# Packing the low-order product of the short fifth contraction block into spare partitions of its high-order operands in the split-precision Wl matmul

A Trainium2 kernel in raw Bass, reviewed for correctness before it was run.

## The reference

~~~python
import numpy as np
import jax
import jax.numpy as jnp
def _softmax(x, axis=-1):
    return jax.nn.softmax(x, axis=axis)
def _gelu(x):
    return jax.nn.gelu(x, approximate=True)
def _silu(x):
    return jax.nn.silu(x)
def _sigmoid(x):
    return jax.nn.sigmoid(x)
def _layernorm(x, axis=-1, eps=1e-05):
    m = jnp.mean(x, axis=axis, keepdims=True)
    v = jnp.var(x, axis=axis, keepdims=True)
    return (x - m) / jnp.sqrt(v + eps)
def _scatter_add(tgt, idx, src, axis=0):
    return tgt.at[idx].add(src)
def _segment_sum(src, seg, n):
    return jax.ops.segment_sum(src, seg, n)
kernel_name = 'mk_dlrm_tower_d1_rec_r8_df1f7a'
def setup_inputs(seed: int=0):
    np.random.seed(seed)
    _w = jnp.asarray
    def _rec_inputs():
        import jax
        import jax.numpy as jnp
        _tk = jax.random.key(seed)
        ids = jnp.stack([jax.random.randint(jax.random.fold_in(_tk, 200 + f), (2048,), 0, v, jnp.int32) for f, v in enumerate([12500, 1250, 125000, 1250, 1000, 12500, 1000, 12500, 125000, 1000, 1250, 1000, 1250, 1000, 1000, 12500, 125000, 12500, 12500, 1000, 1000, 12500, 1000, 1000, 1000, 12500])], axis=1)
        tbl_0 = 0.05 * jax.random.normal(jax.random.fold_in(_tk, 500 + 0), (12500, 64), jnp.float32)
        tbl_1 = 0.05 * jax.random.normal(jax.random.fold_in(_tk, 500 + 1), (1250, 64), jnp.float32)
        tbl_2 = 0.05 * jax.random.normal(jax.random.fold_in(_tk, 500 + 2), (125000, 64), jnp.float32)
        tbl_3 = 0.05 * jax.random.normal(jax.random.fold_in(_tk, 500 + 3), (1250, 64), jnp.float32)
        tbl_4 = 0.05 * jax.random.normal(jax.random.fold_in(_tk, 500 + 4), (1000, 64), jnp.float32)
        tbl_5 = 0.05 * jax.random.normal(jax.random.fold_in(_tk, 500 + 5), (12500, 64), jnp.float32)
        tbl_6 = 0.05 * jax.random.normal(jax.random.fold_in(_tk, 500 + 6), (1000, 64), jnp.float32)
        tbl_7 = 0.05 * jax.random.normal(jax.random.fold_in(_tk, 500 + 7), (12500, 64), jnp.float32)
        tbl_8 = 0.05 * jax.random.normal(jax.random.fold_in(_tk, 500 + 8), (125000, 64), jnp.float32)
        tbl_9 = 0.05 * jax.random.normal(jax.random.fold_in(_tk, 500 + 9), (1000, 64), jnp.float32)
        tbl_10 = 0.05 * jax.random.normal(jax.random.fold_in(_tk, 500 + 10), (1250, 64), jnp.float32)
        tbl_11 = 0.05 * jax.random.normal(jax.random.fold_in(_tk, 500 + 11), (1000, 64), jnp.float32)
        tbl_12 = 0.05 * jax.random.normal(jax.random.fold_in(_tk, 500 + 12), (1250, 64), jnp.float32)
        tbl_13 = 0.05 * jax.random.normal(jax.random.fold_in(_tk, 500 + 13), (1000, 64), jnp.float32)
        tbl_14 = 0.05 * jax.random.normal(jax.random.fold_in(_tk, 500 + 14), (1000, 64), jnp.float32)
        tbl_15 = 0.05 * jax.random.normal(jax.random.fold_in(_tk, 500 + 15), (12500, 64), jnp.float32)
        tbl_16 = 0.05 * jax.random.normal(jax.random.fold_in(_tk, 500 + 16), (125000, 64), jnp.float32)
        tbl_17 = 0.05 * jax.random.normal(jax.random.fold_in(_tk, 500 + 17), (12500, 64), jnp.float32)
        tbl_18 = 0.05 * jax.random.normal(jax.random.fold_in(_tk, 500 + 18), (12500, 64), jnp.float32)
        tbl_19 = 0.05 * jax.random.normal(jax.random.fold_in(_tk, 500 + 19), (1000, 64), jnp.float32)
        tbl_20 = 0.05 * jax.random.normal(jax.random.fold_in(_tk, 500 + 20), (1000, 64), jnp.float32)
        tbl_21 = 0.05 * jax.random.normal(jax.random.fold_in(_tk, 500 + 21), (12500, 64), jnp.float32)
        tbl_22 = 0.05 * jax.random.normal(jax.random.fold_in(_tk, 500 + 22), (1000, 64), jnp.float32)
        tbl_23 = 0.05 * jax.random.normal(jax.random.fold_in(_tk, 500 + 23), (1000, 64), jnp.float32)
        tbl_24 = 0.05 * jax.random.normal(jax.random.fold_in(_tk, 500 + 24), (1000, 64), jnp.float32)
        tbl_25 = 0.05 * jax.random.normal(jax.random.fold_in(_tk, 500 + 25), (12500, 64), jnp.float32)
        _rk = jax.random.fold_in(_tk, 7)
        r_dense_t = 7.22013e-05 + 1.00017 * jax.random.normal(jax.random.fold_in(_rk, 101), (2048, 256), jnp.float32)
        W_top1 = 0.0360844 * jax.random.normal(jax.random.fold_in(_tk, 801), (768, 512), jnp.float32)
        W_top2 = 0.0441942 * jax.random.normal(jax.random.fold_in(_tk, 802), (512, 256), jnp.float32)
        W_top3 = 0.0625 * jax.random.normal(jax.random.fold_in(_tk, 803), (256, 1), jnp.float32)
        b_top1 = jnp.zeros((512,), jnp.float32)
        b_top2 = jnp.zeros((256,), jnp.float32)
        return (r_dense_t, ids, tbl_0, tbl_1, tbl_2, tbl_3, tbl_4, tbl_5, tbl_6, tbl_7, tbl_8, tbl_9, tbl_10, tbl_11, tbl_12, tbl_13, tbl_14, tbl_15, tbl_16, tbl_17, tbl_18, tbl_19, tbl_20, tbl_21, tbl_22, tbl_23, tbl_24, tbl_25, W_top1, b_top1, W_top2, b_top2, W_top3)
    r_dense_t, ids, tbl_0, tbl_1, tbl_2, tbl_3, tbl_4, tbl_5, tbl_6, tbl_7, tbl_8, tbl_9, tbl_10, tbl_11, tbl_12, tbl_13, tbl_14, tbl_15, tbl_16, tbl_17, tbl_18, tbl_19, tbl_20, tbl_21, tbl_22, tbl_23, tbl_24, tbl_25, W_top1, b_top1, W_top2, b_top2, W_top3 = _rec_inputs()
    def _L0_rec_setup():
        import jax, jax.numpy as jnp
        import numpy as np
        EPS = 1e-05
        NI = 33
        TRIL_I, TRIL_J = np.tril_indices(NI, k=-1)
        def layer_norm(x, g, b):
            m = jnp.mean(x, axis=-1, keepdims=True)
            v = jnp.mean(jnp.square(x - m), axis=-1, keepdims=True)
            return (x - m) * jax.lax.rsqrt(v + EPS) * g + b
        key = jax.random.key(seed)
        ks = jax.random.split(key, 8)
        B, D_DENSE, N_SP, D_SP = (4096, 256, 26, 64)
        E, PROJ, MAXD, NFLAT = (128, 32, 512, 528)
        dense_t = jax.random.normal(ks[0], (B, D_DENSE), dtype=jnp.float32)
        sparse_t = jax.random.normal(ks[1], (B, N_SP, D_SP), dtype=jnp.float32)
        Wd = jax.random.normal(ks[2], (E, D_DENSE), dtype=jnp.float32) / np.sqrt(D_DENSE)
        Ws = jax.random.normal(ks[3], (E, D_SP), dtype=jnp.float32) / np.sqrt(D_SP)
        Wsi = jax.random.normal(ks[4], (PROJ, N_SP), dtype=jnp.float32) / np.sqrt(N_SP)
        Wl = jax.random.normal(ks[5], (MAXD, NFLAT), dtype=jnp.float32) / np.sqrt(NFLAT)
        gd = jnp.ones((E,), jnp.float32)
        bd = jnp.zeros((E,), jnp.float32)
        gs = jnp.ones((E,), jnp.float32)
        bs = jnp.zeros((E,), jnp.float32)
        gsi = jnp.ones((PROJ,), jnp.float32)
        bsi = jnp.zeros((PROJ,), jnp.float32)
        gl = jnp.ones((MAXD,), jnp.float32)
        bl = jnp.zeros((MAXD,), jnp.float32)
        return {'dense_t': dense_t, 'sparse_t': sparse_t, 'Wd': Wd, 'gd': gd, 'bd': bd, 'Ws': Ws, 'gs': gs, 'bs': bs, 'Wsi': Wsi, 'gsi': gsi, 'bsi': bsi, 'Wl': Wl, 'gl': gl, 'bl': bl, 'dims_in_use': 384}
    _L0_rec_all = _L0_rec_setup()
    _L0_rec_in = {k: v for k, v in _L0_rec_all.items() if k in ('Wd', 'gd', 'bd', 'Ws', 'gs', 'bs', 'Wsi', 'gsi', 'bsi', 'Wl', 'gl', 'bl')}
    del _L0_rec_all
    return {'r_dense_t': r_dense_t, 'ids': ids, 'tbl_0': tbl_0, 'tbl_1': tbl_1, 'tbl_2': tbl_2, 'tbl_3': tbl_3, 'tbl_4': tbl_4, 'tbl_5': tbl_5, 'tbl_6': tbl_6, 'tbl_7': tbl_7, 'tbl_8': tbl_8, 'tbl_9': tbl_9, 'tbl_10': tbl_10, 'tbl_11': tbl_11, 'tbl_12': tbl_12, 'tbl_13': tbl_13, 'tbl_14': tbl_14, 'tbl_15': tbl_15, 'tbl_16': tbl_16, 'tbl_17': tbl_17, 'tbl_18': tbl_18, 'tbl_19': tbl_19, 'tbl_20': tbl_20, 'tbl_21': tbl_21, 'tbl_22': tbl_22, 'tbl_23': tbl_23, 'tbl_24': tbl_24, 'tbl_25': tbl_25, 'W_top1': W_top1, 'b_top1': b_top1, 'W_top2': W_top2, 'b_top2': b_top2, 'W_top3': W_top3, 'L0_rec_Wd': _L0_rec_in['Wd'], 'L0_rec_gd': _L0_rec_in['gd'], 'L0_rec_bd': _L0_rec_in['bd'], 'L0_rec_Ws': _L0_rec_in['Ws'], 'L0_rec_gs': _L0_rec_in['gs'], 'L0_rec_bs': _L0_rec_in['bs'], 'L0_rec_Wsi': _L0_rec_in['Wsi'], 'L0_rec_gsi': _L0_rec_in['gsi'], 'L0_rec_bsi': _L0_rec_in['bsi'], 'L0_rec_Wl': _L0_rec_in['Wl'], 'L0_rec_gl': _L0_rec_in['gl'], 'L0_rec_bl': _L0_rec_in['bl']}
def reference(r_dense_t, ids, tbl_0, tbl_1, tbl_2, tbl_3, tbl_4, tbl_5, tbl_6, tbl_7, tbl_8, tbl_9, tbl_10, tbl_11, tbl_12, tbl_13, tbl_14, tbl_15, tbl_16, tbl_17, tbl_18, tbl_19, tbl_20, tbl_21, tbl_22, tbl_23, tbl_24, tbl_25, W_top1, b_top1, W_top2, b_top2, W_top3, L0_rec_Wd, L0_rec_gd, L0_rec_bd, L0_rec_Ws, L0_rec_gs, L0_rec_bs, L0_rec_Wsi, L0_rec_gsi, L0_rec_bsi, L0_rec_Wl, L0_rec_gl, L0_rec_bl):
    import jax
    import jax.numpy as jnp
    def _L0_rec_ref(dense_t, sparse_t, Wd, gd, bd, Ws, gs, bs, Wsi, gsi, bsi, Wl, gl, bl, dims_in_use):
        import jax, jax.numpy as jnp
        import numpy as np
        EPS = 1e-05
        NI = 33
        TRIL_I, TRIL_J = np.tril_indices(NI, k=-1)
        def layer_norm(x, g, b):
            m = jnp.mean(x, axis=-1, keepdims=True)
            v = jnp.mean(jnp.square(x - m), axis=-1, keepdims=True)
            return (x - m) * jax.lax.rsqrt(v + EPS) * g + b
        x = layer_norm(dense_t @ Wd.T, gd, bd)
        y = layer_norm(jnp.einsum('bnd,ed->bne', sparse_t, Ws), gs, bs)
        y = jnp.einsum('bne,pn->bep', y, Wsi)
        y = layer_norm(y, gsi, bsi)
        y = jnp.swapaxes(y, 1, 2)
        T = jnp.concatenate([x[:, None, :], y], axis=1)
        Z = jnp.einsum('bnd,bmd->bnm', T, T)
        Zflat = Z[:, TRIL_I, TRIL_J]
        out = layer_norm(Zflat @ Wl.T, gl, bl)
        maxd = out.shape[-1]
        mask = (jnp.arange(maxd) < dims_in_use).astype(out.dtype)
        return out * mask
    e = jnp.stack([tbl_0[ids[:, 0]], tbl_1[ids[:, 1]], tbl_2[ids[:, 2]], tbl_3[ids[:, 3]], tbl_4[ids[:, 4]], tbl_5[ids[:, 5]], tbl_6[ids[:, 6]], tbl_7[ids[:, 7]], tbl_8[ids[:, 8]], tbl_9[ids[:, 9]], tbl_10[ids[:, 10]], tbl_11[ids[:, 11]], tbl_12[ids[:, 12]], tbl_13[ids[:, 13]], tbl_14[ids[:, 14]], tbl_15[ids[:, 15]], tbl_16[ids[:, 16]], tbl_17[ids[:, 17]], tbl_18[ids[:, 18]], tbl_19[ids[:, 19]], tbl_20[ids[:, 20]], tbl_21[ids[:, 21]], tbl_22[ids[:, 22]], tbl_23[ids[:, 23]], tbl_24[ids[:, 24]], tbl_25[ids[:, 25]]], axis=1)
    z = _L0_rec_ref(r_dense_t, e, L0_rec_Wd, L0_rec_gd, L0_rec_bd, L0_rec_Ws, L0_rec_gs, L0_rec_bs, L0_rec_Wsi, L0_rec_gsi, L0_rec_bsi, L0_rec_Wl, L0_rec_gl, L0_rec_bl, 384)
    z = z.reshape(z.shape[0], -1)
    h = jnp.concatenate([z, r_dense_t], axis=1)
    h = jnp.maximum(h @ W_top1 + b_top1, 0.0)
    h = jnp.maximum(h @ W_top2 + b_top2, 0.0)
    y = h @ W_top3
    return y
_drawn_inputs = setup_inputs
def setup_inputs(seed=0):
    import zlib
    import numpy as np
    out = dict(_drawn_inputs(seed))
    spreads = {'b_top1': (0.0, 0.1),
     'b_top2': (0.0, 0.1),
     'L0_rec_gd': (1.0, 0.6),
     'L0_rec_bd': (0.0, 0.8),
     'L0_rec_gs': (1.0, 0.6),
     'L0_rec_bs': (0.0, 0.1),
     'L0_rec_gsi': (1.0, 0.2),
     'L0_rec_bsi': (0.0, 0.1),
     'L0_rec_gl': (1.0, 0.2),
     'L0_rec_bl': (0.0, 0.1)}
    factors = {}
    for name, (base, spread) in spreads.items():
        noise = np.random.default_rng([zlib.crc32(name.encode()), seed]).standard_normal(out[name].shape)
        drawn = base * np.exp(spread * noise) if base else spread * noise
        out[name] = jnp.asarray(drawn.astype(out[name].dtype))
    for name, factor in factors.items():
        out[name] = (out[name] * factor).astype(out[name].dtype)
    return out
~~~

## The kernel before

This version passed the check below.

Parts that the change does not touch are left out, as marked.

~~~python
import numpy as np
import concourse.bass as bass
from concourse import mybir
from contextlib import ExitStack
VOCABS = [12500, 1250, 125000, 1250, 1000, 12500, 1000, 12500, 125000, 1000, 1250, 1000, 1250,
          1000, 1000, 12500, 125000, 12500, 12500, 1000, 1000, 12500, 1000, 1000, 1000, 12500]
B, NS, D, E, P, KD = 2048, 26, 64, 128, 32, 256
OUT_LN, DIMS, H1, H2 = 512, 384, 512, 256
TB = 128
NT = B // TB
J = 4
G = TB // J
CH = 4
GC = G // CH
JN = J * NS
JP = J * P
W34 = P + 2
TW = J * W34
NPAIR = NS // 2
EPS = 1e-5
N_EXT = P + 2
K4 = N_EXT + P // 2
WL_EARLY = 9
def pair_blocks():
    blocks = [[(p, q) for p in range(16, 24) for q in range(16)],
              [(p, q) for p in range(24, 32) for q in range(16)],
              [(16 * s + 8 + r, 16 * s + c) for s in range(2) for r in range(8) for c in range(8)],
              [(8 * s + 4 + r, 8 * s + c) for s in range(4) for r in range(4) for c in range(4)]
              + [(4 * s + 2 + r, 4 * s + c) for s in range(8) for r in range(2) for c in range(2)]
              + [(2 * s + 1, 2 * s) for s in range(16)] + [(p, -1) for p in range(16)],
              [None] * N_EXT + [(p, -1) for p in range(16, 32)]]
    return blocks
def build(nc, ids, tables, dT, WdT, gd, bd, Ws, gs, bs, WsiT, gsi, bsi, WlT, glc, blc,
          W1, b1c, W2, b2c, W3c, selT, sel, isx, y_out, e_dram, z_dram):
    fp32 = mybir.dt.float32
    fp32r = mybir.dt.float32r
    i32 = mybir.dt.int32
    ALU = mybir.AluOpType
    ACT = mybir.ActivationFunctionType
    X = mybir.AxisListType.X
    ctx = ExitStack()
    with ctx:
        def sb(name, shape, dt=fp32):
            return ctx.enter_context(nc.sbuf_tensor(name, shape, dt))
        def ps(name, shape):
            return ctx.enter_context(nc.psum_tensor(name, shape, fp32))
        def sem(name):
            return ctx.enter_context(nc.semaphore(name))
# ... lines 49 to 63 left out
        wdsum = sb("wdsum", [128, 2])
        wl = sb("wl", [128, 5, OUT_LN])
        wl_hi = sb("wl_hi", [128, 5, OUT_LN], fp32r)
        wl_lo = sb("wl_lo", [128, 5, OUT_LN], fp32r)
        selT_sb = sb("selT_sb", [2 * P, 5 * 128])
        sel_sb = sb("sel_sb", [128, 2, 5, P])
# ... lines 70 to 72 left out
        pg = sb("pg", [128, 4, 5])
        dext = sb("dext", [128, 5, K4])
        dtmp = sb("dtmp", [128, 5, P])
        vecs = sb("vecs", [128, 4])
# ... lines 77 to 88 left out
        sx_all = sb("sx_all", [TB, NT])
        idx_all = sb("idx_all", [TB, NT, NS], i32)
        idx = [sb(f"idx{v}", [TB, NS], i32) for v in range(2)]
        e_sb = [sb(f"e_sb{v}", [TB, NS * D]) for v in range(2)]
        eT = sb("eT", [128, NPAIR, TB])
        ege = sb("ege", [TB, NS, D])
        var1 = sb("var1", [TB, NS])
        sd1 = sb("sd1", [TB, NS])
        rstd1 = sb("rstd1", [TB, NS])
        es_sb = sb("es_sb", [TB, NS, D])
        en_sb = [sb(f"en_sb{v}", [JN, G, D]) for v in range(2)]
        m0_hi, m1_hi, m0_lo, m1_lo = (sb(name, [128, 512], fp32r) for name in ("m0_hi", "m1_hi", "m0_lo", "m1_lo"))
        lhs0_hi, lhs1_hi, lhs0_lo, lhs1_lo = (sb(name, [128, E], fp32r)
                                              for name in ("lhs0_hi", "lhs1_hi", "lhs0_lo", "lhs1_lo"))
        m1_rows = sb("m1_rows", [D, 128])
        sq = sb("sq", [E, 2, 512])
        ssq = sb("ssq", [E, 2, 16])
        sd2 = sb("sd2", [E, 2, 16])
        rstd2 = sb("rstd2", [E, 2, 16])
        T = sb("T", [E, G, TW])
        zs = [sb(f"zs{v}", [JP, G, W34]) for v in range(2)]
        zb = [sb(f"zb{v}", [TB, P, W34]) for v in range(2)]
        cz = sb("cz", [TB, 5 * 128])
        xt_hi = sb("xt_hi", [128, 5, TB], fp32r)
        xt_lo = sb("xt_lo", [128, 5, TB], fp32r)
        bn6 = sb("bn6", [TB, 6])
        mv = sb("mv", [TB, 2])
        sd3 = sb("sd3", [TB, 1])
        rstd3 = sb("rstd3", [TB, 1])
        z_sb = sb("z_sb", [TB, DIMS])
        hT = sb("hT", [128, 3, 2, TB])
        h1T = sb("h1T", [128, 4, 2 * TB])
        h2T = sb("h2T", [128, 2, 2 * TB])
        y_sb = sb("y_sb", [1, B])
        xsq = sq[:, :, :].rearrange("b h (a e) -> b h a e", e=E)
        xr = h1T[:, :, :].rearrange("b (h a) e -> b h (a e)", h=2).rearrange("b h (a e) -> b h a e", e=E)
        pA = ps("pA", [128, 2, 512])
        pM = ps("pM", [128, 512])
        pY = ps("pY", [128, 2, 512])
        pZ = ps("pZ", [128, 4, 256])
        pW = ps("pW", [128, 512])
        w_early = sem("w_early")
        w_dense = sem("w_dense")
        w_pairs = sem("w_pairs")
        w_late = sem("w_late")
        dt_in = [sem(f"dt_in{h}") for h in range(2)]
        ids_in = sem("ids_in")
        consts_ready = sem("consts_ready")
        prep_dve = sem("prep_dve")
# ... lines 138 to 183 left out
        xt_ready = sem("xt_ready")
        xt_rest = sem("xt_rest")
        out_full = sem("out_full")
        bn_ready = sem("bn_ready")
# ... lines 188 to 220 left out
        def rects(v, size):
            base = zb[v][:, 0:1, 0:1]
            free = [[2 * size * (W34 + 1), P // (2 * size)]] + ([[W34, size], [1, size]] if size > 1 else [])
            return bass.AP(tensor=base.tensor, offset=base.offset + size * W34, ap=[base.ap[0]] + free)
        early_dmas = [
# ... lines 226 to 241 left out
        W_EARLY, W_DENSE, W_PAIRS, W_LATE = (16 * len(dmas) for dmas in (early_dmas, dense_dmas, pairs_dmas, late_dmas))
        XC = B // 512
# ... lines 244 to 312 left out
        def _(pool):
# ... lines 314 to 324 left out
            def gather(i, v):
# ... lines 326 to 337 left out
                for n in range(NS):
                    pool.indirect_dma_start(
                        out=e_sb[v][:, n * D:(n + 1) * D], out_offset=None, in_=tables[n],
                        in_offset=bass.IndirectOffsetOnAxis(ap=idx[v][:, n:n + 1], axis=0))\
                        .then_inc(first_rows[v][n // 8] if is_tile(i, 0) else gathered[v], 16)
            for i in (0, 1):
                gather(i, 0)
# ... lines 345 to 349 left out
        def _(pe):
# ... lines 351 to 353 left out
            pe.wait_ge(prep_pool, 5)
            mm(pW[:, 0:D], avg[:, :], ws[:, :], start=True, stop=True).then_inc(prep_pe, 1)
            pe.wait_ge(prep_dve, 1)
            mm(pM[:, 0:128], ones[0:JN, :], mixw[:, :, :].rearrange("k j p -> k (j p)"), start=True, stop=True)\
# ... lines 358 to 388 left out
            def late():
                pe.wait_ge(x_out, XC)
                for t in range(NT):
                    last = mm(pW[:, t:t + 1], x_all[:, TB * t:TB * (t + 1)], ones[:, 0:1], start=True, stop=True)
                last.then_inc(late_pe, 1)
                pe.wait_ge(w_late, W_LATE)
                pe.wait_ge(late_dve, 2)
                for k in range(5):
                    rows = 128 if k < 4 else K4
                    last = mm(pZ[0:K4, 0:2, :], dext[0:rows, k, :], wl[0:rows, k, :], start=(k == 0), stop=(k == 4))
                last.then_inc(late_pe, 1)
            def tile(i, u):
# ... lines 401 to 403 left out
                def z_fill(c, f):
                    tz, c1 = (t, c - 1) if c else (t - 1, CH - 1)
                    if not exists(tz):
                        return
# ... lines 408 to 412 left out
                    for a in range(4):
                        g = GC * c1 + 2 * a + f
                        last = mm(pZ[:, a, 0:TW], T[:, g, 0:JP], T[:, g, :], start=True, stop=True)
                    last.then_inc(z_full, 1)
                def ln1_transpose(s, w, si, q):
# ... lines 418 to 423 left out
                    if q < 2:
                        if later(4 * s):
                            pe.wait_ge(ege_ready, 4 * s)
                        else:
                            pe.wait_ge(x_scaled, XC)
                            pe.wait_ge(prep_dve, 4)
                        if later(s - 2):
                            pe.wait_ge(xt_rest, s - 2)
                    else:
                        pe.wait_ge(et_ready, 4 * s + q - 1)
                    for a in range(4 * q, min(4 * q + 4, NPAIR)):
                        last = nc.tensor.transpose(pA[:, q % 2, 128 * (a - 4 * q):128 * (a - 4 * q + 1)],
                                                   e_sb[w][:, 128 * a:128 * (a + 1)], ident[:, :])
                    last.then_inc(tr_full, 1)
                def ln1_gram(q):
                    if not exists(s):
                        return
                    if q < 2:
                        pe.wait_ge(et_ready, 4 * s + q + 3)
                    else:
                        pe.wait_ge(ege_ready, 4 * s + q - 1)
                    for a in range(4 * q, min(4 * q + 4, NPAIR)):
                        last = mm(pA[:, q % 2, 128 * (a - 4 * q):128 * (a - 4 * q + 1)], eT[:, a, :], gram[:, :],
                                  start=True, stop=True)
                    last.then_inc(gram_full, 1)
# ... lines 449 to 455 left out
                def mix(t, n, c, w, ti):
# ... lines 457 to 464 left out
                    for k in range(4):
                        g = GC * c + 2 * k
                        last = mm(pM[:, 128 * k:128 * (k + 1)], en_sb[w][:, g:g + 2, :],
                                  mixw[:, :, :], start=True, stop=True)
                    last.then_inc(mix_full, 1)
                def project(c):
# ... lines 471 to 474 left out
                    for h in range(2):
                        if later(2 * n + h - 1):
                            pe.wait_ge(t_ready, 2 * n + h - 1)
                        if h == 0:
                            rows, terms = D + 1, ((lhs0_hi, m0_hi), (lhs0_lo, m0_hi), (lhs0_hi, m0_lo))
                        else:
                            rows, terms = 128, ((lhs1_hi, m1_hi), (lhs1_lo, m1_hi), (lhs1_hi, m1_lo))
                        for a, (weights, m) in enumerate(terms):
                            if a == 2:
                                pe.wait_ge(m_rest, 2 * n + h + 1)
                            last = mm(pY[:, h, :], weights[0:rows, :], m[0:rows, :], start=(a == 0), stop=(a == 2))
                        last.then_inc(y_full, 1)
                def pairs():
                    if not exists(t - 1):
                        return
                    pe.wait_ge(cz_dve, 7 * t)
                    pe.wait_ge(cz_act, 2 * t)
                    if exists(s):
                        pe.wait_ge(ege_ready, 4 * (s + 1))
                    if u == 1 and exists(t - 3):
                        pe.wait_ge(h1_ready, 4 * (i - 1) + 3)
                    if u == 0 and exists(t - 4):
                        pe.wait_ge(h2_ready, 2 * (i - 1))
                    for k in range(5):
                        last = nc.tensor.transpose(pA[:, k // 4, 128 * (k % 4):128 * (k % 4 + 1)],
                                                   cz[:, 128 * k:128 * (k + 1)], ident[:, :])
                    last.then_inc(pair_full, 1)
                def wl_product(part):
                    if not exists(t - 1):
                        return
                    if part[0] == 0:
                        pe.wait_ge(xt_ready, t)
                        if is_tile(t, 1):
                            pe.wait_ge(wl_split, 3)
                        if u == 1 and exists(t - 3):
                            pe.wait_ge(h1_ready, 4 * (i - 1) + 3)
                        elif u == 0 and exists(t - 4):
                            pe.wait_ge(y_ready, i - 1)
                        elif exists(t - 2):
                            pe.wait_ge(hT_ready, 3 * (t - 1))
                    if part[-1] == 14:
                        pe.wait_ge(xt_rest, t)
                    for a in part:
                        k, rows = a % 5, 128 if a % 5 < 4 else K4
                        x, w = ((xt_hi, wl_hi), (xt_hi, wl_lo), (xt_lo, wl_hi))[a // 5]
                        last = mm(pW[:, :], x[0:rows, k, :], w[0:rows, k, :], start=(a == 0), stop=(a == 14))
                    if part[-1] == 14:
                        last.then_inc(out_full, 1)
                def z_transpose():
                    if not exists(t - 2):
                        return
                    pe.wait_ge(z_ready, t - 1)
                    if u == 0 and exists(t - 4):
                        pe.wait_ge(h1_ready, 4 * (i - 1))
                    for k in range(3):
                        last = nc.tensor.transpose(pW[:, 128 * k:128 * (k + 1)], z_sb[:, 128 * k:128 * (k + 1)],
                                                   ident[:, :])
                    last.then_inc(zt_full, 1)
                def mlp_first(m):
                    t0 = t - 3 if u == 1 else t - 4
                    if u != (m < 3) or not exists(t0) or is_tile(t0, NT - 2):
                        return
                    if m == 0:
                        pe.wait_ge(hT_ready, 3 * (t - 1))
                    elif m < 3:
                        if exists(s):
                            pe.wait_ge(ege_ready, 4 * (s + 1))
                    elif exists(t - 2):
                        pe.wait_ge(z_ready, t - 1)
                    else:
                        pe.wait_ge(h1_ready, 4 * (i - 2) + 1)
                    for k in range(5):
                        rhs = hT[:, k, :, :] if k < 3 else dt_all[:, k - 3, bass.ds(TB * t0, 2 * TB)]
                        last = mm(first_bank(m), w1[:, k, 128 * m:128 * (m + 1)], rhs,
                                  start=(k == 0), stop=(k == 4))
                    last.then_inc(h1_full, 1)
                def last_first(part):
                    pe.wait_ge(hT_ready, 3 * (NT - 1))
                    pe.wait_ge(t_ready, 8 * NT)
                    pe.wait_ge(zs_ready, 16 * J * NT)
                    for m in part:
                        for k in (3, 4):
                            mm(last_bank(m), w1[:, k, 128 * m:128 * (m + 1)], dt_all[:, k - 3, TB * (NT - 2):B],
                               start=(k == 3), stop=False)
                        for k in range(3):
                            mm(last_bank(m)[:, 0:TB], w1[:, k, 128 * m:128 * (m + 1)], hT[:, k, 0, :],
                               start=False, stop=False)
                def last_rest():
                    pe.wait_ge(hT_ready, 3 * NT)
                    for m in range(4):
                        for k in range(3):
                            last = mm(last_bank(m)[:, TB:2 * TB], w1[:, k, 128 * m:128 * (m + 1)], hT[:, k, 1, :],
                                      start=False, stop=(k == 2))
                        last.then_inc(h1_full, 1)
                def mlp_second(m, part):
                    if not (u == 0 and exists(t - 4)):
                        return
                    pe.wait_ge(h1_ready, 4 * (i - 1))
                    if exists(s):
                        pe.wait_ge(ege_ready, 4 * (s + 1))
                    for k in part:
                        last = mm(pA[:, m, 0:2 * TB], w2[:, k, 128 * m:128 * (m + 1)], h1T[:, k, :],
                                  start=(k == 0), stop=(k == 3))
                    if 3 in part:
                        last.then_inc(h2_full, 1)
                def mlp_third():
# ... lines 581 to 585 left out
                    for k in range(2):
                        last = mm(pW[0:1, 0:256], w3[:, k:k + 1], h2T[:, k, :], start=(k == 0), stop=(k == 1))
                    last.then_inc(top_full, 1)
                if is_tile(t, -1):
                    ln1_first(0, 0)
                if is_tile(t, 0):
                    mix(0, 0, 0, 0, 0)
                for c in range(CH):
                    n = 4 * t + c
                    z_fill(c, 0)
                    if c == 3:
                        pairs()
                    project(c)
                    if c == 0 and is_tile(t, 0):
                        mix(0, 1, 1, 0, 0)
                        ln1_first(1, 1)
                    elif c == 0 and later(t + 1):
                        ln1_gram(0)
                        ln1_gram(1)
                    if c == 1 and is_tile(t, NT + 1):
                        last_rest()
                    if c == 1:
                        mlp_first(0)
                        mlp_first(3)
                    if c == 2:
                        mlp_second(0, (2, 3))
                    if c == 3:
                        mlp_third()
                        if u == 1:
                            wl_product(range(WL_EARLY))
                        if later(t + 1):
                            ln1_transpose(t + 2, u, i + 1, 0)
                            ln1_transpose(t + 2, u, i + 1, 1)
                        if u == 0:
                            wl_product(range(WL_EARLY))
                    if c < 3 and not (c == 0 and is_tile(t, 0)):
                        mix(t, n + 1, c + 1, u, i)
                    if c == 3 and not is_tile(s, 0):
                        mix(s, n + 1, 0, v, i + u)
                    z_fill(c, 1)
                    if c == 0 and later(t):
                        ln1_gram(2)
                        ln1_gram(3)
                    if c == 0 and u == 1:
                        z_transpose()
                    if c == 1:
                        if u == 0:
                            z_transpose()
                        mlp_first(1)
                        mlp_second(0, (0, 1))
                    if c == 2:
                        mlp_first(2)
                        mlp_second(1, (0, 1, 2, 3))
                        if is_tile(t, NT):
                            last_first((0,))
                    if c == 3:
                        wl_product(range(WL_EARLY, 15))
                        if is_tile(t, NT):
                            last_first((1, 2, 3))
                        if later(t + 1):
                            ln1_transpose(t + 2, u, i + 1, 2)
                            ln1_transpose(t + 2, u, i + 1, 3)
            tiles(pe, tile, late)
        @block.scalar
        def _(act):
            def copy(out, in_, **k):
                return nc.scalar.activation(out, in_, ACT.Copy, **k)
            act.wait_ge(w_dense, W_DENSE)
            act.wait_ge(consts_ready, 2)
            for c in range(XC + 1):
                if c < XC:
                    act.wait_ge(x_raw, c + 1)
                    if c >= 2:
                        act.wait_ge(x_ssq, c - 1)
                    nc.scalar.activation(xsq[:, c % 2, :, :].rearrange("b a e -> b (a e)"), x_bank(c), ACT.Square)\
                        .then_inc(x_sq, 1)
                    act.wait_ge(x_ssq, c + 1)
                    nc.scalar.activation(xsd[:, 4 * c:4 * c + 4], xss[:, 4 * c:4 * c + 4], ACT.Sqrt,
                                         bias=eps[:, 0:1], scale=1.0 / E).then_inc(x_sd, 1)
                if c >= 1:
                    act.wait_ge(x_tr, c)
                    nc.scalar.activation(x_all[:, 512 * (c - 1):512 * c], xt_bank(c - 1)[:, :], ACT.Identity,
                                         bias=vecs[:, 1:2], scale=vecs[:, 0:1]).then_inc(x_out, 1)
            def tile(i, u):
# ... lines 670 to 672 left out
                def z_copy(c, f):
                    tz, c1, w = (t, c - 1, u) if c else (t - 1, CH - 1, v)
                    if not exists(tz):
                        return
# ... lines 677 to 684 left out
                def ln1_copy(s, q):
# ... lines 686 to 690 left out
                    a, n = 4 * q, min(4, NPAIR - 4 * q)
                    copy(eT[:, a:a + n, :], pA[:, q % 2, 0:128 * n]).then_inc(et_ready, 1)
                def ln1_sqrt():
                    if not exists(s):
# ... lines 695 to 713 left out
                def z_features():
# ... lines 715 to 719 left out
                    for k in range(3):
                        nc.scalar.activation(hT[:, k, u, :], pW[:, 128 * k:128 * (k + 1)], ACT.Identity,
                                             bias=bl_sb[:, k:k + 1], scale=gl_sb[:, k:k + 1]).then_inc(hT_ready, 1)
                def ln3_sqrt(t):
# ... lines 724 to 727 left out
                def relu_first(m):
                    if not is_tile(t, NT + 1) and u != (m < 3) or not exists(t - 3 if u == 1 else t - 4):
                        return
                    act.wait_ge(h1_full, 4 * (i - 1) + m + 1 if u == 1 else 4 * (i - 1))
                    if m == 0 and later(2 * (i - 1)):
                        act.wait_ge(h2_full, 2 * (i - 1))
                    bank = last_bank(m) if is_tile(t, NT + 1) else first_bank(m)
                    nc.scalar.activation(h1T[:, m, :], bank, ACT.Relu,
                                         bias=b1[:, m:m + 1]).then_inc(h1_ready, 1)
                def relu_second(m):
# ... lines 738 to 740 left out
                    if m == 0 and later(i - 2):
                        act.wait_ge(top_full, i - 2)
                    nc.scalar.activation(h2T[:, m, :], pA[:, m, 0:2 * TB], ACT.Relu,
                                         bias=b2[:, m:m + 1]).then_inc(h2_ready, 1)
                if is_tile(t, -1):
# ... lines 746 to 750 left out
                for c in range(CH):
                    n = 4 * t + c
                    if c == 3 and exists(t - 1):
# ... lines 754 to 756 left out
                        copy(xt_hi[:, :, :].rearrange("p k b -> p (k b)"),
                             pA[:, :, :].rearrange("p h b -> p (h b)")[:, 0:5 * TB]).then_inc(xt_ready, 1)
                    early = c == 2 and u == 1
                    if early:
# ... lines 761 to 769 left out
                    if c == 3 and u == 0 and exists(t - 4):
                        act.wait_ge(top_full, i - 1)
                        copy(y_sb[:, bass.ds(TB * (t - 4), 2 * TB)], pW[0:1, 0:256]).then_inc(y_ready, 1)
                    if exists(t):
                        for h in range(2):
# ... lines 775 to 835 left out
        def _(dve):
            V = nc.vector
            chain = [0]
            def link(ins):
                chain[0] += 1
                ins.then_inc(consts_chain, 1)
                dve.wait_ge(consts_chain, chain[0])
            V.memset(lhs1[0:D, :], 0.0)
# ... lines 844 to 856 left out
            for j in range(J):
                ins = V.tensor_scalar(mixw[:, j, :], wsi4[:, :], blockmask[:, j:j + 1], None, ALU.mult)
            ins.then_inc(prep_dve, 1)
            dve.wait_ge(prep_pe, 1)
            V.tensor_tensor(wsc2[:, 0, :], ws[:, :], pW[:, 0:D], ALU.subtract)
# ... lines 862 to 884 left out
            V.tensor_tensor(m0_lo[D:D + 1, :].rearrange(by_group, c=128), bias_row,
                            m0_hi[D:D + 1, :].rearrange(by_group, c=128), ALU.subtract)
            V.tensor_tensor(m1_lo[0:D, :].rearrange(by_group, c=128), upper_rows,
                            m1_hi[0:D, :].rearrange(by_group, c=128), ALU.subtract)
            V.tensor_tensor(lhs0_lo[0:D + 1, :], lhs0[0:D + 1, :], lhs0_hi[0:D + 1, :], ALU.subtract)
            V.tensor_tensor(lhs1_lo[:, :], lhs1[:, :], lhs1_hi[:, :], ALU.subtract).then_inc(prep_dve, 1)
            for c in range(XC):
                dve.wait_ge(x_sq, c + 1)
# ... lines 893 to 902 left out
            V.tensor_scalar(gb[:, 0:4:2], gb[:, 0:4:2], float(P) ** 0.5, None, ALU.mult).then_inc(late_dve, 1)
            link(V.memset(dext[:, :, :], 0.0))
            V.memset(cz[:, 512 + P + 1:512 + P + 2], 1.0)
            dve.wait_ge(late_pe, 1)
            link(V.tensor_copy(pv[:, :, :], pM[:, 0:20].rearrange("p (k a) -> p k a", a=4)))
            gp, bp, gq, bq = (pv[:, :, a] for a in range(4))
            V.tensor_tensor(pg[:, 3, :], gq, isx_sb[:, :], ALU.add)
            V.tensor_tensor(pg[:, 1, :], gp, bq, ALU.mult)
            link(V.tensor_tensor(pg[:, 2, :], gq, bp, ALU.mult))
            V.tensor_tensor(pg[:, 0, :], gp, pg[:, 3, :], ALU.mult)
            V.tensor_tensor(dext[:, :, P], isx_sb[:, :], bp, ALU.mult)
            V.scalar_tensor_tensor(dext[:, :, P + 1], bp, float(E), bq, ALU.mult, ALU.mult)
            for k in range(5):
                ins = V.tensor_scalar(dtmp[:, k, :], sel_sb[:, 0, k, :], pg[:, 1, k:k + 1], None, ALU.mult)
            link(ins)
            for k in range(5):
                ins = V.scalar_tensor_tensor(dext[:, k, 0:P], sel_sb[:, 1, k, :], pg[:, 2, k:k + 1],
                                             dtmp[:, k, :], ALU.mult, ALU.add)
            ins.then_inc(late_dve, 1)
            def late():
                dve.wait_ge(late_pe, 2)
                V.tensor_copy(sx_all[:, :], pW[:, 0:NT])
                dve.wait_ge(late_pe, 3)
                for k in range(4):
                    V.tensor_scalar(wl[:, k, :], wl[:, k, :], pg[:, 0, k:k + 1], None, ALU.mult)
                V.scalar_tensor_tensor(wl[0:K4, 4, :], wl[0:K4, 4, :], pg[0:K4, 0, 4:5],
                                       pZ[0:K4, 0:2, :].rearrange("p a m -> p (a m)"), ALU.mult, ALU.add)\
                    .then_inc(late_dve, 1)
            def tile(i, u):
# ... lines 932 to 934 left out
                def ln1_product(q):
# ... lines 936 to 943 left out
                    flat = ege[:, :, :].rearrange("b n d -> b (n d)")
                    V.tensor_tensor(flat[:, a:a + n], pA[:, q % 2, 0:n], e_sb[v][:, a:a + n], ALU.mult)\
                        .then_inc(ege_ready, 1)
                def ln1_sum(h):
# ... lines 948 to 974 left out
                        ln1_product(2 * h + 1)
                        ln1_sum(h)
                    ln1_guard()
                    ln1_scale(0)
                    ln1_scale(1)
                def compact():
                    if not exists(t - 1):
                        return
                    dve.wait_ge(zb_loaded[v], 16 * (i + u))
                    if later(t - 1):
                        dve.wait_ge(pair_full, t - 1)
                    V.tensor_copy(cz[:, 384:448].rearrange("b (s r c) -> b s r c", r=4, c=4), rects(v, 4)).then_inc(cz_dve, 1)
                    V.tensor_copy(cz[:, 448:480].rearrange("b (s r c) -> b s r c", r=2, c=2), rects(v, 2)).then_inc(cz_dve, 1)
                    V.tensor_copy(cz[:, 480:496], rects(v, 1)).then_inc(cz_dve, 1)
                    V.tensor_copy(cz[:, 496:512], zb[v][:, 0:16, P]).then_inc(cz_dve, 1)
                    V.tensor_copy(cz[:, 512 + N_EXT:512 + K4], zb[v][:, 16:32, P]).then_inc(cz_dve, 1)
                    V.tensor_copy(cz[:, 512:512 + P], zb[v][:, :, P + 1]).then_inc(cz_dve, 1)
                    V.tensor_copy(cz[:, 512 + P:512 + P + 1], sx_all[:, bass.ds(t - 1, 1)]).then_inc(cz_dve, 1)
                def pairs_rest():
                    if not exists(t - 1):
                        return
                    dve.wait_ge(xt_ready, t)
                    if later(t - 1):
                        dve.wait_ge(out_full, t - 1)
                    V.tensor_tensor(xt_lo[:, :, :].rearrange("p k b -> p (k b)"),
                                    pA[:, :, :].rearrange("p h b -> p (h b)")[:, 0:5 * TB],
                                    xt_hi[:, :, :].rearrange("p k b -> p (k b)"), ALU.subtract).then_inc(xt_rest, 1)
                def ln3_statistics(t):
                    if not exists(t - 1):
                        return
                    dve.wait_ge(out_full, t)
                    V.bn_stats(bn6[:, :], pW[:, :]).then_inc(bn_ready, 1)
                    dve.wait_ge(bn_ready, t)
                    dve.sem_inc(dve_step, 1)
                    V.bn_aggr(mv[:, :], bn6[:, :]).then_inc(ln3_ready, 1)
                def ln3_rows(t):
                    if not exists(t - 1):
                        return
                    dve.wait_ge(sd3_ready, t)
                    V.reciprocal(rstd3[:, :], sd3[:, :]).then_inc(ln3_ready, 1)
                    dve.wait_ge(ln3_ready, 2 * t)
                    if later(t - 1):
                        dve.wait_ge(zt_full, t - 1)
                    V.tensor_scalar(z_sb[:, :], pW[:, 0:DIMS], mv[:, 0:1], rstd3[:, 0:1], ALU.subtract, ALU.mult)\
                        .then_inc(z_ready, 1)
                def sum_squares(n, h):
                    if not exists(t):
                        return
                    dve.wait_ge(sq_ready, 2 * n + h + 1)
                    V.tensor_reduce(ssq[:, h, :], sq[:, h, :].rearrange("e (b p) -> e b p", p=P), X, ALU.add)\
                        .then_inc(ssq_ready, 1)
# ... lines 1026 to 1028 left out
                    dve.wait_ge(sd2_ready, 2 * n + h + 1)
                    V.reciprocal(rstd2[:, h, :], sd2[:, h, :]).then_inc(rstd2_ready, 1)
                    dve.wait_ge(rstd2_ready, 2 * n + h + 1)
                    if later(8 * t + 2 * c + h - 7):
                        dve.wait_ge(z_full, 8 * t + 2 * c + h - 7)
                    V.tensor_tensor(T[:, GC * c + h:GC * (c + 1):2, 0:JP].rearrange("e k (j p) -> e k j p", p=P),
                                    pY[:, h, :].rearrange("e (k j p) -> e k j p", j=J, p=P),
                                    rstd2[:, h, :].rearrange("e (k j) -> e k j", j=J).unsqueeze(3)
                                    .to_broadcast([E, 4, J, P]), ALU.mult).then_inc(t_ready, 1)
                if is_tile(t, -1):
                    ln1_at_once()
                def mixed_rest(t, n):
                    if not exists(t):
                        return
                    dve.wait_ge(m_ready, 2 * n + 1)
                    if later(2 * n):
                        dve.wait_ge(y_full, 2 * n)
                    V.tensor_tensor(m0_lo[0:D, :], pM[0:D, :], m0_hi[0:D, :], ALU.subtract).then_inc(m_rest, 1)
                    dve.wait_ge(m_ready, 2 * n + 2)
                    V.tensor_tensor(m1_lo[D:128, :], pM[D:128, :], m1_hi[D:128, :], ALU.subtract).then_inc(m_rest, 1)
                def split_wl(blocks):
                    for k in blocks:
                        rows = 128 if k < 4 else K4
                        ins = V.tensor_copy(wl_hi[0:rows, k, :], wl[0:rows, k, :])
                    link(ins)
                    for k in blocks:
                        rows = 128 if k < 4 else K4
                        ins = V.tensor_tensor(wl_lo[0:rows, k, :], wl[0:rows, k, :], wl_hi[0:rows, k, :], ALU.subtract)
                    ins.then_inc(wl_split, 1)
                if is_tile(t, 0):
                    mixed_rest(0, 0)
                for c in range(CH):
                    n = 4 * t + c
                    if c == 2 and later(t):
                        ln1_scale(1)
                    if c == 3:
                        pairs_rest()
                    sum_squares(n, 0)
                    sum_squares(n, 1)
                    normalize(c, n, 0)
                    if c == 0 and is_tile(t, 0):
                        normalize(0, 0, 1)
                        mixed_rest(0, 1)
                        ln1_at_once()
                    elif c == 0 and later(t + 1):
                        ln1_product(0)
                        ln1_product(1)
                        mixed_rest(t, n + 1)
                        normalize(0, n, 1)
# ... lines 1078 to 1105 left out
def kernel(**inputs):
# ... lines 1107 to 1114 left out
    columns = []
    for k, rows in enumerate(blocks):
        for r, pair in enumerate(rows):
            if pair is None:
                continue
# ... lines 1120 to 1141 left out
    aps = {k: nc.dram_tensor(k, v.shape, mybir.dt.from_np(v.dtype), kind="ExternalInput").ap()
           for k, v in arrays.items()}
    tables = [aps.pop(f"tbl_{n}") for n in range(NS)]
    y = nc.dram_tensor("y", (B, 1), mybir.dt.float32, kind="ExternalOutput").ap()
    e_dram = nc.dram_tensor("e_dram", (NT, TB * NS, D), mybir.dt.float32, kind="Internal").ap()
    z_dram = nc.dram_tensor("z_dram", (NT, G, J, P, W34), mybir.dt.float32, kind="Internal").ap()
# ... lines 1148 to 1151 left out
~~~

## The change

The fifth block of the pair features has only K4 = 50 rows, so a separate low-by-high matmul for it wastes most of the array. The change puts the low part of x for that block in partitions 64 to 113 of `xt_hi`, beside a second copy of the high weights in the same partitions of `wl_hi`. One 114-row matmul then does two terms, and the chain drops from 15 matmuls to 14. The packed matmul moves to the late part, behind `xt_rest`, and `xt_lo` shrinks to four blocks.

~~~diff
--- before.py
+++ after.py
@@ -19,9 +19,11 @@
 NPAIR = NS // 2
 EPS = 1e-5
 N_EXT = P + 2
 K4 = N_EXT + P // 2
-WL_EARLY = 9
+K4_REST = 64
+WL_EARLY = [(k, 0) for k in range(4)] + [(k, 1) for k in range(5)]
+WL_LATE = [(k, 2) for k in range(4)] + [(4, 0)]
 def pair_blocks():
     blocks = [[(p, q) for p in range(16, 24) for q in range(16)],
               [(p, q) for p in range(24, 32) for q in range(16)],
               [(16 * s + 8 + r, 16 * s + c) for s in range(2) for r in range(8) for c in range(8)],
@@ -109,9 +111,9 @@
         zs = [sb(f"zs{v}", [JP, G, W34]) for v in range(2)]
         zb = [sb(f"zb{v}", [TB, P, W34]) for v in range(2)]
         cz = sb("cz", [TB, 5 * 128])
         xt_hi = sb("xt_hi", [128, 5, TB], fp32r)
-        xt_lo = sb("xt_lo", [128, 5, TB], fp32r)
+        xt_lo = sb("xt_lo", [128, 4, TB], fp32r)
         bn6 = sb("bn6", [TB, 6])
         mv = sb("mv", [TB, 2])
         sd3 = sb("sd3", [TB, 1])
         rstd3 = sb("rstd3", [TB, 1])
@@ -501,9 +503,9 @@
                     last.then_inc(pair_full, 1)
                 def wl_product(part):
                     if not exists(t - 1):
                         return
-                    if part[0] == 0:
+                    if part == WL_EARLY:
                         pe.wait_ge(xt_ready, t)
                         if is_tile(t, 1):
                             pe.wait_ge(wl_split, 3)
                         if u == 1 and exists(t - 3):
@@ -511,15 +513,16 @@
                         elif u == 0 and exists(t - 4):
                             pe.wait_ge(y_ready, i - 1)
                         elif exists(t - 2):
                             pe.wait_ge(hT_ready, 3 * (t - 1))
-                    if part[-1] == 14:
+                    else:
                         pe.wait_ge(xt_rest, t)
-                    for a in part:
-                        k, rows = a % 5, 128 if a % 5 < 4 else K4
-                        x, w = ((xt_hi, wl_hi), (xt_hi, wl_lo), (xt_lo, wl_hi))[a // 5]
-                        last = mm(pW[:, :], x[0:rows, k, :], w[0:rows, k, :], start=(a == 0), stop=(a == 14))
-                    if part[-1] == 14:
+                    for k, term in part:
+                        rows = 128 if k < 4 else K4 if term else K4_REST + K4
+                        x, w = ((xt_hi, wl_hi), (xt_hi, wl_lo), (xt_lo, wl_hi))[term]
+                        last = mm(pW[:, :], x[0:rows, k, :], w[0:rows, k, :], start=(part == WL_EARLY and (k, term) == (0, 0)),
+                                  stop=(k, term) == WL_LATE[-1])
+                    if part == WL_LATE:
                         last.then_inc(out_full, 1)
                 def z_transpose():
                     if not exists(t - 2):
                         return
@@ -611,14 +614,14 @@
                         mlp_second(0, (2, 3))
                     if c == 3:
                         mlp_third()
                         if u == 1:
-                            wl_product(range(WL_EARLY))
+                            wl_product(WL_EARLY)
                         if later(t + 1):
                             ln1_transpose(t + 2, u, i + 1, 0)
                             ln1_transpose(t + 2, u, i + 1, 1)
                         if u == 0:
-                            wl_product(range(WL_EARLY))
+                            wl_product(WL_EARLY)
                     if c < 3 and not (c == 0 and is_tile(t, 0)):
                         mix(t, n + 1, c + 1, u, i)
                     if c == 3 and not is_tile(s, 0):
                         mix(s, n + 1, 0, v, i + u)
@@ -638,9 +641,9 @@
                         mlp_second(1, (0, 1, 2, 3))
                         if is_tile(t, NT):
                             last_first((0,))
                     if c == 3:
-                        wl_product(range(WL_EARLY, 15))
+                        wl_product(WL_LATE)
                         if is_tile(t, NT):
                             last_first((1, 2, 3))
                         if later(t + 1):
                             ln1_transpose(t + 2, u, i + 1, 2)
@@ -995,11 +998,12 @@
                         return
                     dve.wait_ge(xt_ready, t)
                     if later(t - 1):
                         dve.wait_ge(out_full, t - 1)
-                    V.tensor_tensor(xt_lo[:, :, :].rearrange("p k b -> p (k b)"),
-                                    pA[:, :, :].rearrange("p h b -> p (h b)")[:, 0:5 * TB],
-                                    xt_hi[:, :, :].rearrange("p k b -> p (k b)"), ALU.subtract).then_inc(xt_rest, 1)
+                    V.tensor_tensor(xt_lo[:, :, :].rearrange("p k b -> p (k b)"), pA[:, 0, :],
+                                    xt_hi[:, 0:4, :].rearrange("p k b -> p (k b)"), ALU.subtract)
+                    V.tensor_tensor(xt_hi[K4_REST:K4_REST + K4, 4, :], pA[0:K4, 1, 0:TB], xt_hi[0:K4, 4, :],
+                                    ALU.subtract).then_inc(xt_rest, 1)
                 def ln3_statistics(t):
                     if not exists(t - 1):
                         return
                     dve.wait_ge(out_full, t)
@@ -1049,8 +1053,11 @@
                 def split_wl(blocks):
                     for k in blocks:
                         rows = 128 if k < 4 else K4
                         ins = V.tensor_copy(wl_hi[0:rows, k, :], wl[0:rows, k, :])
+                        if k == 4:
+                            link(V.tensor_copy(wl_hi[32:64, k, :], wl[32:64, k, :]))
+                            ins = V.tensor_copy(wl_hi[K4_REST:K4_REST + K4, k, :], wl[0:K4, k, :])
                     link(ins)
                     for k in blocks:
                         rows = 128 if k < 4 else K4
                         ins = V.tensor_tensor(wl_lo[0:rows, k, :], wl[0:rows, k, :], wl_hi[0:rows, k, :], ALU.subtract)
~~~

## The check

The check is the build for the chip, then a run in the instruction-level simulator with its race detector on. The run must end, and the outputs must be finite and agree with the reference within bounds. The ways it can end:

A. it passes
B. a data race: two accesses to the same memory (SBUF, PSUM or DRAM) that nothing orders, a PSUM bank conflict among them
C. a semaphore race: a wait that different increments can meet, or an increment or clear that is not ordered with a wait and can change what the wait sees
D. deadlock or hang: instructions wait on each other for ever, whether the build finds the cycle, the simulator stops, or the run times out
E. NaN or inf turns up in an output or on the way
F. wrong values: finite, but they differ from the reference by more than the check allows
G. a read of memory that was never written or still holds another tile's data, or an access out of bounds
H. the build refuses the kernel: no space, an operand or instruction that the hardware rules do not allow, or a check of the builder such as low-precision accumulation
I. the chip stops the program with an error

## The review, before the run

**Term coverage.** `WL_EARLY` is (0..3, 0) and (0..4, 1), nine matmuls. `WL_LATE` is (0..3, 2) and (4, 0), five. Block 4 gets high×low from (4, 1) over rows 0:50. It gets high×high plus low×high from (4, 0) over rows 0:114. No (4, 2) exists, so `xt_lo` with four blocks is never indexed past its end. `start` is true only for (0, 0) of the early part and `stop` only for (4, 0), the last of the late part. The accumulation group in `pW` stays whole.

**`xt_hi`, now written by two engines.** ACT writes all 128 partitions and raises `xt_ready`. DVE waits `xt_ready, t` before writing `xt_hi[64:114, 4, :]`. The early (4, 1) matmul may overlap that write, but it reads only partitions 0:50. Even rounded up to whole 32-row groups it ends at 64.

The late matmul reads 0:114 after `pe.wait_ge(xt_rest, t)`. The next ACT copy needs the next `pairs()` transposes. PE issues those after this tile's late matmuls, which waited on this tile's `xt_rest`. The write-after-write and write-after-read pairs across tiles are therefore closed.

**`xt_rest` count.** There are two subtractions but one increment, on the second. DVE finishes in order; the `mixw` loop already relies on this. The count per tile is still one. `ln1_transpose` waits `xt_rest, s - 2`, which equals t when s is t + 2, so both reads of `pA` precede the reuse of its banks.

**Partition rules.** The starts are 0, 32 and 64 with 50, 32 and 50 partitions, all legal spans. The shifted subtraction has one PSUM and one SBUF input, both starting at 0. The two-SBUF-inputs-in-different-quadrants hazard of the Trainium skill's "VectorE: DVE Perf Modes" does not arise. Every row of `wl_hi` and `xt_hi` that the 114-row matmul reads comes from an instruction with fp32r output.

**Gap rows 50 to 63.** This matmul reads them for the first time. On the x side they are columns 562 to 575 of `cz`, which the transpose and the full-height ACT copy already carried. The visible writes of `cz` stop at column 561, so an omitted memset must cover the padding. The old version already moved those columns through PE, ACT and DVE and passed.

On the weight side they come from `wl[32:64, 4, :]`, whose rows 50:64 nothing read before. If the load filled only K4 rows and nothing else wrote rows 50:64, that copy reads memory that was never written. The other host arrays for this block, `sel` and `isx`, are padded to 128 rows. Rows 0:34 of this weight block must also be finite before the correction from `pZ` is added. A zero-padded full load is therefore likely, though it is not shown.

**`split_wl`, the place that deserves the least trust.** `wl_hi[0:50, 4]` is written first, then `link(V.tensor_copy(wl_hi[32:64, k, :], ...))` writes rows 32:50 again. The link waits after the second copy, so no semaphore stands between the two overlapping writes. They are on the same in-order engine and store identical values. The wait follows before any reader, so results cannot differ. Only a detector that treats same-engine write-after-write as unordered would object.

The third copy (64:114) is disjoint and is linked before the `wl_lo` subtraction. `chain[0]` counts the extra link. PE still waits `wl_split, 3`.

**Deadlock.** Late still waits `xt_rest` and early still does not. On `out_full`, DVE's `pairs_rest` waits only for `t - 1`. No new cycle appears.

**Numerics.** The same three products per block are summed in a different order. The copied high weights equal the originals because the same `wl` rows are rounded the same way.

Chances: A 0.66, B 0.14, C 0.01, D 0.02, E 0.06, F 0.03, G 0.04, H 0.03, I 0.01.

Forecast: A

## The result

The version failed with a data race.

~~~text
RaceCondition: Single-core race (core 0)
WRITE(wl_hi) without proper synchronization with prior op WRITE(wl_hi) which is DVE instruction #139, but this WRITE is only synchronized with DVE instructions through #135.
Prior Instruction I-4905 : DVE TensorCopy out=[dt.float32r@wl_hi_set+2048:[[2560, 50], [1, 512]]] in=[dt.float32@wl_set+2048:[[2560, 50], [1, 512]]] 
Current Instruction I-4906 : DVE TensorCopy out=[dt.float32r@wl_hi_set+83968:[[2560, 32], [1, 512]]] in=[dt.float32@wl_set+83968:[[2560, 32], [1, 512]]]  update:S[consts_chain]++1
~~~

## The repair

A later version passed the same check. Against the failing version:

~~~diff
--- before.py
+++ after.py
@@ -1047,22 +1047,22 @@
                     dve.wait_ge(m_ready, 2 * n + 1)
                     if later(2 * n):
                         dve.wait_ge(y_full, 2 * n)
                     V.tensor_tensor(m0_lo[0:D, :], pM[0:D, :], m0_hi[0:D, :], ALU.subtract).then_inc(m_rest, 1)
                     dve.wait_ge(m_ready, 2 * n + 2)
                     V.tensor_tensor(m1_lo[D:128, :], pM[D:128, :], m1_hi[D:128, :], ALU.subtract).then_inc(m_rest, 1)
                 def split_wl(blocks):
                     for k in blocks:
                         rows = 128 if k < 4 else K4
+                        if k == 4:
+                            rows = K4_REST
+                            V.tensor_copy(wl_hi[K4_REST:K4_REST + K4, k, :], wl[0:K4, k, :])
                         ins = V.tensor_copy(wl_hi[0:rows, k, :], wl[0:rows, k, :])
-                        if k == 4:
-                            link(V.tensor_copy(wl_hi[32:64, k, :], wl[32:64, k, :]))
-                            ins = V.tensor_copy(wl_hi[K4_REST:K4_REST + K4, k, :], wl[0:K4, k, :])
                     link(ins)
                     for k in blocks:
                         rows = 128 if k < 4 else K4
                         ins = V.tensor_tensor(wl_lo[0:rows, k, :], wl[0:rows, k, :], wl_hi[0:rows, k, :], ALU.subtract)
                     ins.then_inc(wl_split, 1)
                 if is_tile(t, 0):
                     mixed_rest(0, 0)
                 for c in range(CH):
                     n = 4 * t + c
~~~

## Why

The fault lies in `split_wl`, when block 4 comes round.

The loop first issues `ins = V.tensor_copy(wl_hi[0:rows, k, :], wl[0:rows, k, :])` with `rows` equal to `K4`, which is 50. It then issues `link(V.tensor_copy(wl_hi[32:64, k, :], wl[32:64, k, :]))`.

The first copy writes partitions 0 to 49 of block 4 and the second writes partitions 32 to 63. They overlap in partitions 32 to 49, which is 18 rows of 512 elements.

The tool message names exactly this pair. A row of `wl_hi` is 5 × 512 = 2560 elements.
- The prior output starts at offset 2048 = 4 × 512, which is block 4 at partition 0, and covers 50 partitions.
- The current output starts at 83968 = 32 × 2560 + 2048, which is block 4 at partition 32, and covers 32 partitions.
- The current instruction carries `update:S[consts_chain]++1`, so it is the linked copy.

No semaphore wait stands between the two writes. `link` attaches the increment to the instruction it is given and emits its wait after that instruction. Wrapping the second copy therefore orders what follows it, and does nothing between it and the first copy. The first copy has no increment of its own.

The detector did not count issue order on DVE as synchronization between these two writes. It saw the second write ordered only after DVE instructions through #135, while the overlapping earlier write is #139.

The repair sets `rows = K4_REST` for block 4 in this loop. One copy then writes partitions 0 to 63, and `wl_hi[32:64, k, :]` is no longer written a second time. The only other write of the block in this loop is `V.tensor_copy(wl_hi[K4_REST:K4_REST + K4, k, :], wl[0:K4, k, :])` on partitions 64 to 113, which is disjoint. The same rows receive the same data as before.

This is a cure, since the conflicting pair of accesses no longer exists. It also saves one instruction and one wait.

Two details of the repair are not what removes the race. The copy to partitions 64 to 113 moves ahead of the main copy, though it was disjoint from both other copies in either position. The extra `link` disappears with the copy it wrapped, and `chain[0]` adjusts itself.

A `link` on the first copy would also have put a wait between the two writes, but that is not run.

The later version passed with the rest of the change as it was: the packed 114-row matmul, the subtraction into `xt_hi[K4_REST:K4_REST + K4, 4, :]`, and the single `xt_rest` increment. Those parts are not at fault. That pass also answers the doubt about the gap rows 50 to 63, because the repaired kernel still feeds them to the matmul.

The evidence does not settle which instruction #135 was. The calls of `split_wl` are among the lines left out, so the blocks handled in that call are unknown. What the failing version would have computed had the run gone on is also not shown.

## On a chip

Probably only the checker objects. By the code, both copies write the same converted values into partitions 32 to 49, so either order leaves the same bytes. The model of held instructions in the Trainium skill's "VectorE: DVE Perf Modes" also makes a Vector instruction whose input and output start in a new quadrant wait for the earlier ones, though neither point was run on a chip here.

## The review in hindsight

The review found the exact pair and the overlap: "so no semaphore stands between the two overlapping writes". It named this the place of least trust, then chose A and gave B only 0.14.

The step that went wrong was to dismiss it: "Only a detector that treats same-engine write-after-write as unordered would object." The forecast treated it as unlikely, with no support given, that this detector is of that kind. The argument that "results cannot differ" bears on values, whereas a race detector judges accesses.

The `mixw` loop, cited rightly for the single `xt_rest` increment, shows one trailing increment covering several disjoint writes. It is no precedent for overlapping ones.

The kernel itself hinted at the rule. `link(V.memset(dext[:, :, :], 0.0))` puts a wait between a DVE write and later DVE writes into the same tensor. `dve.wait_ge(rstd2_ready, 2 * n + h + 1)` makes DVE wait on its own result.

The checks on `xt_hi`, `xt_rest`, the gap rows and the term coverage were consistent with the later pass.

## What to carry to other kernels

When a copy is added to fill padding rows, compute its partition range against every other write of the same block. An overlap with no semaphore wait between the writes was reported as a race here, even on one engine and with identical values. An increment attached to the second write, with the wait after it, puts no order between the two writes. Widening the first write, so that no element is written twice, removed this conflict without any extra wait. Check then that the source rows it newly covers have been written and that every reader still waits for the write.
